# A change to a kernel

A Trainium2 kernel in raw Bass. Each change is traced through the code before it is run; then its result is given, and at the end why.

## The inputs

The reference program's inputs, by name, type and shape:

~~~text
x: float32 [128, 32, 256]
itok_B_1_198: int32 [128]
itok_Bx257_0_4111: int32 [128, 257]
itok_B_37_3939: int32 [128]
L0_cond_weights: float32 [200, 32, 32]
L1_cond_Wq: float32 [256, 256]
L1_cond_Wk: float32 [128, 256]
L1_cond_Wv: float32 [128, 256]
L1_cond_Wo: float32 [256, 256]
L1_cond_q_norm_scale: float32 [32]
L1_cond_k_norm_scale: float32 [32]
L1_cond_k_blocks: float32 [4112, 4, 16, 32]
L1_cond_v_blocks: float32 [4112, 4, 16, 32]
~~~

## The kernel

This version passes the check below. Parts that the changes do not touch are left out, as marked.

~~~python
import numpy as np
import concourse.bass as bass
from concourse import mybir
from contextlib import ExitStack
F32 = mybir.dt.float32
I32 = mybir.dt.int32
ALU = mybir.AluOpType
ACT = mybir.ActivationFunctionType
AX = mybir.AxisListType
P = 128
B, T, D = 128, 32, 256
H, G, HD = 8, 4, 32
H2 = H // G
HALF = HD // 2
BLOCK, WINDOW = 16, 128
NBLK = 257
# ... lines 17 to 21 left out
BW = G * BLOCK * HD
TOK = G * HD
TPS = P // T
NT = B // TPS
NG = NT // 2
SLOTS = 11
PADDED = 16
BACK = WINDOW // BLOCK
WR = 3
# ... lines 31 to 36 stand in the diff
TWO_PI_A, TWO_PI_B = 6.28125, 0.0019350051879882812
TWO_PI_C = float(2 * np.pi - TWO_PI_A - TWO_PI_B)
ROUND = float(1.5 * 2 ** 23)
PI_IN = 3.1415925
def constants():
# ... lines 42 to 44 left out
    row = lambda a: np.tile(np.asarray(a, np.float64).reshape(1, -1), (P, 1))
    parts = {
# ... lines 47 to 55 left out
        "eps": np.full((P, 1), EPS),
        "slot": row(np.arange(SLOTS)),
# ... lines 58 to 67 stand in the diff
        at[name] = (n, a.shape[1])
        n += a.shape[1]
    return np.concatenate([a.astype(np.float32) for a in parts.values()], axis=1), at
def build(nc, at, x, cond, table, kv_lens, l0_w, wq, wk, wv, wo, q_scale, k_scale, k_blocks, v_blocks, consts, out):
    with ExitStack() as ctx:
        def sb(name, cols, dt=F32):
            return ctx.enter_context(nc.sbuf_tensor(name, [P, cols], dt))
        def sem(name):
            return ctx.enter_context(nc.semaphore(name))
        l0_rows = nc.dram_tensor("l0_rows", (B, T * HD), F32, kind="Internal").ap()
        new_kv = nc.dram_tensor("new_kv", (B * T, 2 * TOK), F32, kind="Internal").ap()
        upd = [nc.dram_tensor(n, (NW, BW), F32, kind="Internal").ap() for n in ("updated_k", "updated_v")]
        X = sb("x_res", NT * D)
        Q = sb("q_rows", NT * D)
        CST = sb("consts", consts.shape[1])
        WO_T = sb("wo_t", H2 * D)
        WQ_T = sb("wq_t", 2 * D)[:, :]
        RSTD_Q = sb("rstd_q", NT * H)
        ROWS = sb("rows", 512)[:, :]
        small = sb("small", 520)
        ints = sb("ints", 120, I32)
        ARENA = sb("arena", 31744)
        def c(name, a=0, b=None):
            s, n = at[name]
            return CST[:, s + a:s + (n if b is None else b)]
        x3 = X[:, :].rearrange("p (j d) -> p j d", d=D)
        q3 = Q[:, :].rearrange("p (j d) -> p j d", d=D)
        used = [0]
        def cut(n):
            s = used[0]
            used[0] += n
            return small[:, s:s + n]
        kv_f, a_f, r_f = cut(1), cut(1), cut(1)
        slot_no, blk = cut(SLOTS), cut(PADDED)
        by_tile = cut(2 * NT)
        pos, hi, lo = cut(NT), cut(NT), cut(NT)
# ... lines 104 to 111 stand in the diff
            n_cols[0] += n
            return ints[:, s:s + n]
        kv_i, a_i, cond_i = icut(1), icut(1), icut(1)
        base_idx, win_idx = icut(WR), icut(WR * BLOCK)
        idx_cache, idx_upd = icut(NG), icut(NG)
# ... lines 117 to 132 stand in the diff
        A1 = R0 + 8192
        L0_W = region(A1, NT * HD).rearrange("p (j d) -> p j d", d=HD)
        W_DIAG = [region(A1 + 1024 + P * i, P) for i in range(8)]
        W_DIAG4 = [region(A1 + 1024 + 512 * i, 512).rearrange("p (j s d) -> p j s d", j=4, s=TPS) for i in range(2)]
# ... lines 137 to 172 stand in the diff
        cand_set, win_set, base_set, lhs_set, idx_ps, idx_set = (sem(n) for n in (
            "cand_set", "win_set", "base_set", "lhs_set", "idx_ps", "idx_set"))
        turned, kept_w, angles, sines, cosines, gains, tables_q, tables_k = (sem(n) for n in (
            "turned", "kept_w", "angles", "sines", "cosines", "gains", "tables_q", "tables_k"))
        l0_w_set, w_diag_set, l0_done, x1s_set, x1_kept, x1_turned, x1t_set, kv_done, kv_kept = (sem(n) for n in (
            "l0_w_set", "w_diag_set", "l0_done", "x1s_set", "x1_kept", "x1_turned", "x1t_set", "kv_done", "kv_kept"))
        k_squared, k_crossed, k_summed, k_added, k_root, k_roped, kv_stored = (sem(n) for n in (
            "k_squared", "k_crossed", "k_summed", "k_added", "k_root", "k_roped", "kv_stored"))
        xq_set, xq_turned, xqt_set, q_done, q_kept = (sem(n) for n in (
# ... lines 182 to 189 stand in the diff
        v_in = [sem(f"v_in{i}") for i in range(2)]
        kt_set, vt_set, q_scaled, qd_set, mask_set = (sem(n) for n in (
            "kt_set", "vt_set", "q_scaled", "qd_set", "mask_set"))
        scored, masked, probs, p_turned, p_kept, v_turned, v_kept = (sem(n) for n in (
# ... lines 194 to 197 left out
        KC, KN = 4, NT // 4
        QC, QN = 8, NT // 8
        def table_parts(cos_tab, sin_tab, g0):
            sin, cos = (a.rearrange("p (j f) -> p j f", f=HALF) for a in (ANG[1], ANG[2]))
            return [(tab[:, :, HALF * half:HALF * (half + 1)], trig,
# ... lines 203 to 208 stand in the diff
            sp.dma_start(kv_i, kv_lens.rearrange("(b o) -> b o", o=1)).then_inc(ints_in, 16)
            sp.dma_start(TBL_I, table).then_inc(ints_in, 16)
            sp.dma_start(CST[:, :], consts).then_inc(consts_in, 16)
# ... lines 212 to 239 stand in the diff
                    sp.wait_ge(y_set, 2 * g + b2 + 1)
                    sp.dma_start(out_tiles[bass.ds(2 * g + b2, 1)].rearrange("o p t -> p (o t)"),
                                 Y[b2]).then_inc(y_sent[b2], 16)
# ... lines 243 to 245 left out
        def _(pool):
            steps = [0]
            def link(ins):
                steps[0] += 1
                ins.then_inc(pool_step, 1)
                pool.wait_ge(pool_step, steps[0])
            pool.dma_start(cond_i, cond.rearrange("(b o) -> b o", o=1)).then_inc(cond_in, 16)
            pool.wait_ge(cond_in, 16)
            pool.indirect_dma_start(Q[:, 0:T * HD], None, l0_w.rearrange("s c d -> s (c d)"),
                                    bass.IndirectOffsetOnAxis(cond_i, 0), bounds_check=CONDS - 1,
# ... lines 256 to 263 stand in the diff
                wide = [P, 4, TPS, HD]
                pool.tensor_tensor(W_DIAG4[q % 2], L0_W[:, 4 * q:4 * q + 4, :].unsqueeze(2).to_broadcast(wide),
                                   c("same_quadrant").rearrange("p (s d) -> p s d", s=TPS).unsqueeze(1).to_broadcast(wide),
                                   ALU.mult).then_inc(w_diag_set, 1)
# ... lines 268 to 333 stand in the diff
                    pool.wait_ge(qd_set, n - 1)
                pool.tensor_tensor(QS[n % 2].rearrange("p (h d) -> p h d", d=HD),
# ... lines 336 to 346 left out
        def _(dve):
            steps = [0]
            def link(ins):
                steps[0] += 1
                ins.then_inc(dve_step, 1)
                dve.wait_ge(dve_step, steps[0])
# ... lines 353 to 362 left out
            link(dve.tensor_scalar(slot_no, c("slot"), a_f, -float(BACK), ALU.add, ALU.add))
            link(dve.tensor_scalar(slot_no, slot_no, 0.0, float(NBLK - 1), ALU.max, ALU.min))
            link(dve.memset(blk, SKIP))
            for s in range(SLOTS):
                dve.scalar_tensor_tensor(MATCHES[:, NBLK * s:NBLK * (s + 1)], c("column"), slot_no[:, s:s + 1], TBL,
                                         ALU.is_equal, ALU.mult, accum_out=blk[:, s:s + 1]).then_inc(dve_step, 1)
# ... lines 369 to 375 stand in the diff
            dve.wait_ge(spread_ps, 1)
            link(dve.tensor_scalar(pos, PS[6][:, 0:NT], c("t"), None, ALU.add))
# ... lines 378 to 398 left out
            dve.tensor_scalar(a2, a2, -2.0, 1.0, ALU.mult, ALU.add).then_inc(cosines, 1)
            dve.wait_ge(cosines, 1)
            for part in table_parts(COS_K, SIN_K, 2 * HD):
# ... lines 402 to 428 stand in the diff
            steps[0] += SLOTS
            dve.wait_ge(dve_step, steps[0])
# ... lines 431 to 435 left out
            place = c("seq_of_slot").unsqueeze(2).to_broadcast([P, 8, PADDED])
            link(dve.tensor_tensor(lhs[0], blk.unsqueeze(1).to_broadcast([P, 8, PADDED]), place, ALU.mult))
# ... lines 438 to 464 stand in the diff
                qt = q3[:, tiles, :].rearrange("p j (h d) -> p j h d", d=HD)
                ta, tb = (a.rearrange("p (j h d) -> p j h d", j=QN, h=H) for a in (TA, TB))
                wide = [P, QN, H, HD]
                dve.wait_ge(q_squared, n + 1)
                dve.tensor_reduce(ss, SQ.rearrange("p (h d) -> p h d", d=HD), AX.X, ALU.add).then_inc(q_summed, 1)
                dve.tensor_tensor(ta, qt, COS_Q[:, tiles, :].unsqueeze(2).to_broadcast(wide), ALU.mult).then_inc(dve_step, 1)
                for half in range(2):
                    dve.tensor_tensor(tb[:, :, :, HALF * half:HALF * (half + 1)],
                                      qt[:, :, :, HALF * (1 - half):HALF * (2 - half)],
                                      SIN_Q[:, tiles, HALF * half:HALF * (half + 1)].unsqueeze(2).to_broadcast([P, QN, H, HALF]),
                                      ALU.mult).then_inc(dve_step, 1)
                dve.wait_ge(dve_step, base + 4 * n + 3)
                dve.tensor_tensor(qt, ta, tb, ALU.add).then_inc(dve_step, 1)
                dve.wait_ge(q_root, n + 1)
# ... lines 479 to 501 stand in the diff
                dve.wait_ge(got[p], 16 * (g - p) + 32)
                cols = slice(BW // 2 * half, BW // 2 * (half + 1))
                dve.transpose(turned[p][:, cols].rearrange("p (g k o) -> p g o k", g=G // 2, o=BLOCK),
                              buf[p][:, cols].rearrange("p (g o d) -> p g o d", g=G // 2, d=HD)).then_inc(done, 1)
            unit = dve.alloc_register("units_scored")
            dve.reg_mov(unit, 0)
            def spread_q(n, b2):
                dve.wait_ge(q_scaled, n + 1)
                for rg in range(TPS):
                    ins = dve.transpose(QD[b2][T * rg:T * (rg + 1), :, T * rg:T * (rg + 1)],
                                        QS[b2][T * rg:T * (rg + 1), :].rearrange("p (h d) -> p h d", d=HD))
                ins.then_inc(qd_set, 1)
            def mask_lower(n):
                dve.tensor_scalar(LOWER, c("neg_dist"), lo[:, bass.ds(n, 1)], 0.0, ALU.add, ALU.max).then_inc(mask_set, 1)
            def mask(n, b2):
                dve.wait_ge(mask_set, 2 * n + 1)
                dve.scalar_tensor_tensor(MASK[b2], c("dist"), hi[:, bass.ds(n, 1)], LOWER, ALU.subtract, ALU.max).then_inc(mask_set, 1)
# ... lines 519 to 525 stand in the diff
                    dve.tensor_tensor_reduce(out=PR[b2][:, h, :], in0=PS[S_BANK[b2][g]][:, KEYS * h2:KEYS * (h2 + 1)],
                                             in1=MASK[b2], scale=1.0, scalar=HUGE, op0=ALU.add, op1=ALU.min,
                                             accum_out=NMAX[b2][:, h:h + 1]).then_inc(masked, 1)
# ... lines 529 to 545 left out
            def stage(n, m, i):
# ... lines 547 to 572 left out
                    scale_o(n - 2, b2)
                if new:
# ... lines 575 to 587 stand in the diff
                for m in range(4):
                    stage(4 * i + m, m, i)
# ... lines 590 to 592 left out
        def _(act):
# ... lines 594 to 616 left out
            def tiles8(k):
                for u in range(8):
                    j, slot = 8 * k + u, u % 2
                    static = isinstance(k, int)
                    turned_x1(j, slot)
                    if not static or j + 1 < NT:
                        stage_x1(j + 1, 1 - slot)
                        keep_x1(j + 1, 1 - slot)
                    if not static or j:
                        keep_kv(j - 1, 1 - slot)
            stage_x1(0, 0)
            keep_x1(0, 0)
            tiles8(0)
            with act.Fori(1, NT // 8 - 1) as k:
# ... lines 631 to 638 stand in the diff
            def keep_q(j, slot):
                act.wait_ge(q_done, j + 1)
                act.activation(Q[:, bass.ds(D * j, D)], PS[4 + slot][:, 0:D], ACT.Copy).then_inc(q_kept, 1)
            def root_q(n):
# ... lines 643 to 681 stand in the diff
                    act.wait_ge(masked, 8 * n + h + 1)
                    act.activation(PR[b2][:, h, :], PR[b2][:, h, :], ACT.Exp, bias=NMAX[b2][:, h:h + 1], scale=-1.0,
                                   accum_out=SUMS[b2][:, h:h + 1]).then_inc(probs, 1)
# ... lines 685 to 715 left out
        def _(pe):
# ... lines 717 to 723 left out
            for e in range(H2):
                for o in range(2):
                    ins = pe.transpose(PS[2][:, D * e + P * o:D * e + P * (o + 1)],
                                       W_RAW[:, 4 + o, P * e:P * (e + 1)], ident)
            ins.then_inc(turned, 1)
            pe.wait_ge(spread_rhs, 2)
            pe.matmul(PS[6][:, 0:2 * NT], c("token_of_seq"), by_tile, start=True, stop=True).then_inc(spread_ps, 1)
            pe.wait_ge(diag_set, 4)
            pe.matmul(PS[7][:, :], c("ones"), DIAG, start=True, stop=True).then_inc(rows_ps, 1)
            def layer0(k, u):
# ... lines 734 to 739 stand in the diff
                    pe.wait_ge(x1s_set, j + 1)
                    for half in range(2):
                        ins = pe.transpose(PS[2 + slot][:, P * half:P * (half + 1)], X1S[slot][:, P * half:P * (half + 1)], ident)
# ... lines 743 to 759 stand in the diff
            ins.then_inc(idx_ps, 1)
# ... lines 761 to 778 stand in the diff
                ago = S_AGO[b2][g]
                if not isinstance(n, int) or 4 * n + g >= ago:
                    pe.wait_ge(masked, 8 * n + 2 * (g - ago + 1))
                for h2 in range(H2):
                    ins = pe.matmul(PS[S_BANK[b2][g]][:, KEYS * h2:KEYS * (h2 + 1)], QD[b2][:, H2 * g + h2, :],
# ... lines 784 to 867 left out
    ins = {
        "x": x, "cond": itok_B_1_198, "table": itok_Bx257_0_4111, "kv_lens": itok_B_37_3939, "l0_w": L0_cond_weights,
        "wq": L1_cond_Wq, "wk": L1_cond_Wk, "wv": L1_cond_Wv, "wo": L1_cond_Wo,
        "q_scale": L1_cond_q_norm_scale, "k_scale": L1_cond_k_norm_scale,
        "k_blocks": L1_cond_k_blocks, "v_blocks": L1_cond_v_blocks, "consts": table,
    }
# ... lines 874 to 879 left out
~~~

## The check

Each version is built for the chip and then run in the instruction-level simulator with its race detector on. The run must end, and the outputs must be finite and agree with the reference within bounds. A version can fail by a data race, a semaphore race, a deadlock, NaN or inf, wrong values, a read of memory that it has not written, or a refusal by the build. The simulator fills memory that was never written with NaN and refuses most reads of bytes that still belong to an earlier tile. The race detector takes semaphore waits and drains, with what follows from them, as order. Queue order serves between TensorE's matmuls and transposes, except in the row-tile case below; on another engine it does not order a compute instruction's write after an earlier compute instruction's read, whatever the distance. It also counts as data races, when nothing orders them, two engines on one PSUM bank and 32-partition quadrant, reads included; two matmuls from different row tiles of one tiling mode into one bank and quadrant; and two Pool instructions in which different Q7 cores both read or both write the same 16 partitions, the cores being counted from each operand's start partition. A wait on an engine's compute instruction covers its earlier compute instructions. Most reads of SBUF or PSUM bytes last written under another tensor's name are refused, padding included.

## Change 1, to the kernel above

~~~diff
--- before.py
+++ after.py
@@ -31,6 +31,8 @@
 KEYS = SLOTS * BLOCK
 CH = KEYS // 2
 NW = WR * B
+SPREAD = (0, 2, 1)
+ORDER = (2, 0, 1)
 SKIP = 65536.0
 BIG = float(2.0 ** 100)
 HUGE = 3.0e38
@@ -58,10 +60,10 @@
         "column": row(np.arange(NBLK)),
         "inv_freq": row(1.0 / np.float32(THETA) ** (np.arange(HALF, dtype=np.float32) / np.float32(HALF))),
         "off": row(np.arange(BLOCK)),
-        "first_token": row(T * np.arange(B) + 1),
+        "first_code": row(T * np.arange(B) + BLOCK + 1),
         "dist": row(dist * BIG),
         "neg_dist": row(-dist * BIG),
-        "writer": row(np.arange(NW) + 1),
+        "writer": row([B * j + b + 1 for j in SPREAD for b in range(B)]),
     }
     at, n = {}, 0
     for name, a in parts.items():
@@ -104,8 +106,8 @@
         qk_gain = cut(4 * HD)
         match, miss = cut(SLOTS), cut(SLOTS)
         ss, sd = cut(HD), cut(HD)
-        won = small[:, 460:508]
-        assert used[0] <= 460
+        won, won_whole = cut(WR * BLOCK), cut(WR)
+        assert used[0] <= 520
         n_cols = [0]
         def icut(n):
             s = n_cols[0]
@@ -117,16 +119,10 @@
         def region(s, n):
             return ARENA[:, s:s + n]
         BASE = [[region(4096 * j + 2048 * kv, BW) for kv in range(2)] for j in range(WR)]
-        W_RAW = region(0, 1536).rearrange("p (o d) -> p o d", d=D)
-        TBL_I = ARENA[:, 1536:1536 + NBLK].bitcast(I32)
-        TBL = region(1536 + NBLK, NBLK)
-        ANG = [region(2050 + 512 * i, NT * HALF) for i in range(3)]
-        EQ = region(3586, WR * NW)
-        JUNK = region(4738, NW)
-        DIAG = region(5122, 512)
-        CAND = region(5634, WR * BLOCK * B).rearrange("p (o j b) -> p o j b", j=WR, b=B)
-        MATCHES = region(5634, SLOTS * NW)
-        LHS = [region(5634 + 4224 + P * i, P) for i in range(2)]
+        W_RAW = region(8192, 1536).rearrange("p (o d) -> p o d", d=D)
+        TBL_I = ARENA[:, 9728:9728 + NBLK].bitcast(I32)
+        TBL = region(9728 + NBLK, NBLK)
+        ANG = [region(10242 + 512 * i, NT * HALF) for i in range(3)]
         R0 = 12288
         MERGE = [region(R0 + 4096 * j, BLOCK * 2 * TOK) for j in range(WR)]
         ROW = region(R0, NT * 2 * TOK).rearrange("p (j c) -> p j c", c=2 * TOK)
@@ -137,36 +133,46 @@
         W_KV = region(A1 + 2048, 2 * D).rearrange("p (c n) -> p c n", c=2)
         X1S = [region(A1 + 2560 + D * i, D) for i in range(2)]
         X1T = [region(A1 + 3072 + D * i, D) for i in range(2)]
-        SS_K, SD_K = region(A1 + 3584, NT * G), region(A1 + 3584 + NT * G, NT * G)
         SQ, TA, TB = (region(24576 + 1024 * i, 1024) for i in range(3))
+        DIAG = SQ[:, 0:512]
+        JUNK = [region(25600 + 2 * B * i, 2 * B) for i in range(8)]
         TABS = [region(27648 + 1024 * i, NT * HD).rearrange("p (j d) -> p j d", d=HD) for i in range(4)]
         COS_Q, SIN_Q, COS_K, SIN_K = TABS
-        XQS = [region(29696 + D * i, D) for i in range(2)]
-        XQT = [region(30208 + D * i, D) for i in range(2)]
-        KG = [region(2048 * i, BW) for i in range(2)]
-        VG = [region(4096 + 2048 * i, BW) for i in range(2)]
-        KT = [region(8192 + 2048 * i, BW) for i in range(2)]
-        VT = [region(12288 + 2048 * i, BW) for i in range(2)]
-        PR = [region(16384 + H * KEYS * i, H * KEYS).rearrange("p (h k) -> p h k", k=KEYS) for i in range(2)]
-        PT = [region(19200 + 2048 * i, 2048) for i in range(2)]
-        VR = [region(23296 + 1024 * i, 1024) for i in range(2)]
-        QD = [region(25344 + 1024 * i, 1024).rearrange("p (h n) -> p h n", n=P) for i in range(2)]
-        AT = [region(27392 + D * i, D) for i in range(2)]
-        RB = region(27904, D)
-        Y = [region(28160 + D * i, D) for i in range(2)]
-        R32 = [region(28672 + D * i, D) for i in range(2)]
-        QS = [region(29184 + D * i, D) for i in range(2)]
-        MASK = [region(29696 + KEYS * i, KEYS) for i in range(2)]
-        LOWER = region(30048, KEYS)
-        NMAX = [region(30224 + H * i, H) for i in range(2)]
-        SUMS = [region(30240 + H * i, H) for i in range(2)]
+        SS_K, SD_K = RSTD_Q[:, 0:NT * G], RSTD_Q[:, NT * G:2 * NT * G]
+        def spare(at_, n):
+            return Q[:, T * HD + at_:T * HD + at_ + n]
+        MATCHES = spare(0, SLOTS * NW)
+        CAND = spare(0, BLOCK * 2 * B).rearrange("p (o j b) -> p o j b", j=2, b=B)
+        COVERS = spare(4224, BLOCK * B).rearrange("p (o b) -> p o b", b=B)
+        EQ = spare(4224, WR * NW)
+        LHS = [spare(4224 + WR * NW + P * i, P) for i in range(2)]
+        CODE = spare(4224 + 2048, WR * B)
+        XQS = sb("xq_now", D)[:, :]
+        XQT = [sb(f"xq_turned{i}", D)[:, :] for i in range(2)]
+        KG = [region(24576, BW), region(28672, BW)]
+        VG = [region(26624, BW), region(0, BW)]
+        KT = [region(12288, BW), region(2048, BW)]
+        VT = [region(14336, BW), region(4096, BW)]
+        PR = [region(6144 + H * KEYS * i, H * KEYS).rearrange("p (h k) -> p h k", k=KEYS) for i in range(2)]
+        QD = [region(8960 + 1024 * i, 1024).rearrange("p (h n) -> p h n", n=P) for i in range(2)]
+        AT = [region(11008 + D * i, D) for i in range(2)]
+        R32 = [region(11520 + D * i, D) for i in range(2)]
+        RB = region(12032, D)
+        PT = [region(16384 + 2048 * i, 2048) for i in range(2)]
+        VR = [region(20480 + 1024 * i, 1024) for i in range(2)]
+        Y = [region(22528 + D * i, D) for i in range(2)]
+        QS = [region(23040 + D * i, D) for i in range(2)]
+        MASK = [region(23552 + KEYS * i, KEYS) for i in range(2)]
+        LOWER = region(23904, KEYS)
+        NMAX = [region(24080 + H * i, H) for i in range(2)]
+        SUMS = [region(24096 + H * i, H) for i in range(2)]
         PS = [ctx.enter_context(nc.psum_tensor(f"bank{i}", [P, 512], F32)) for i in range(8)]
         S_BANK = ((0, 1, 2, 0), (1, 2, 0, 1))
         S_AGO = ((2, 2, 5, 3), (3, 3, 3, 3))
         O_PS, R_PS, Y_PS = PS[6][:, 0:D], PS[7][:, 0:D], PS[7][:, D:2 * D]
         consts_in, ints_in, w_in, gain_in, l0_got, l0_kept, l0_in = (sem(n) for n in (
             "consts_in", "ints_in", "w_in", "gain_in", "l0_got", "l0_kept", "l0_in"))
-        x_in, cond_in = sem("x_in"), sem("cond_in")
+        x_in, cond_in = [sem(f"x_in{n}") for n in range(4)], sem("cond_in")
         dve_step, pool_step, act_step = sem("dve_step"), sem("pool_step"), sem("act_step")
         spread_rhs, spread_ps, diag_set, rows_ps, rows_set = (sem(n) for n in (
             "spread_rhs", "spread_ps", "diag_set", "rows_ps", "rows_set"))
@@ -182,8 +188,9 @@
             "xq_set", "xq_turned", "xqt_set", "q_done", "q_kept"))
         base_in = [sem(f"base_in{j}") for j in range(WR)]
         won_in = [sem(f"won_in{j}") for j in range(WR)]
-        laid_k, laid_v, merged_k, merged_v, upd_stored = (sem(n) for n in (
-            "laid_k", "laid_v", "merged_k", "merged_v", "upd_stored"))
+        laid_k, laid_v, laid_v2, merged_k, merged_v = (sem(n) for n in (
+            "laid_k", "laid_v", "laid_v2", "merged_k", "merged_v"))
+        upd_stored = [sem(f"upd_stored{j}") for j in range(WR)]
         q_squared, q_summed, q_root, q_rstd = (sem(n) for n in ("q_squared", "q_summed", "q_root", "q_rstd"))
         cleared = sem("cleared")
         k_in = [sem(f"k_in{i}") for i in range(2)]
@@ -203,6 +210,14 @@
                      qk_gain[:, g0 + g:g0 + g + HALF].unsqueeze(1).to_broadcast([P, NT, HALF]))
                     for tab, half, trig, g in ((cos_tab, 0, cos, 0), (cos_tab, 1, cos, HALF),
                                                (sin_tab, 0, sin, HD + HALF), (sin_tab, 1, sin, 0))]
+        def lay(copy, merge, base, kv, done, *more):
+            copy(merge.rearrange("p (o c) -> p o c", o=BLOCK)[:, :, TOK * kv:TOK * (kv + 1)]
+                 .rearrange("p o (g d) -> p g o d", g=G),
+                 base[kv].rearrange("p (g o d) -> p g o d", g=G, o=BLOCK), *more).then_inc(done, 1)
+        def lay_back(copy, base, merge, kv, done, *more):
+            copy(base[kv].rearrange("p (g o d) -> p g o d", g=G, o=BLOCK),
+                 merge.rearrange("p (o c) -> p o c", o=BLOCK)[:, :, TOK * kv:TOK * (kv + 1)]
+                 .rearrange("p o (g d) -> p g o d", g=G), *more).then_inc(done, 1)
         block = ctx.enter_context(nc.Block())
         @block.sync
         def _(sp):
@@ -212,28 +227,29 @@
             sp.dma_start(W_RAW[:, 0:2, :], wq.rearrange("(o p) d -> p o d", p=P)).then_inc(w_in, 16)
             sp.dma_start(W_RAW[:, 2, :], wk).then_inc(w_in, 16)
             sp.dma_start(W_RAW[:, 3, :], wv).then_inc(w_in, 16)
+            sp.wait_ge(l0_got, 16)
+            sp.dma_start(l0_rows, Q[:, 0:T * HD]).then_inc(l0_kept, 16)
+            sp.dma_start(qk_gain[:, 0:HD], q_scale.rearrange("(o d) -> o d", o=1).to_broadcast([P, HD])).then_inc(gain_in, 16)
+            sp.dma_start(qk_gain[:, 2 * HD:3 * HD], k_scale.rearrange("(o d) -> o d", o=1).to_broadcast([P, HD])).then_inc(gain_in, 16)
             for o in range(2):
                 for e in range(H2):
                     sp.dma_start(W_RAW[:, 4 + o, P * e:P * (e + 1)].rearrange("p (g d) -> p g d", d=HD),
                                  wo[P * o:P * (o + 1), :].rearrange("p (g e d) -> p e g d", e=H2, d=HD)[:, e]).then_inc(w_in, 16)
-            sp.dma_start(qk_gain[:, 0:HD], q_scale.rearrange("(o d) -> o d", o=1).to_broadcast([P, HD])).then_inc(gain_in, 16)
-            sp.dma_start(qk_gain[:, 2 * HD:3 * HD], k_scale.rearrange("(o d) -> o d", o=1).to_broadcast([P, HD])).then_inc(gain_in, 16)
-            sp.wait_ge(l0_got, 16)
-            sp.dma_start(l0_rows, Q[:, 0:T * HD]).then_inc(l0_kept, 16)
             x_tiles = x.rearrange("(j s) c t -> (s c) j t", s=TPS)
-            for n in range(2):
-                sp.dma_start(x3[:, 16 * n:16 * n + 16, :], x_tiles[:, 16 * n:16 * n + 16, :]).then_inc(x_in, 16)
-            sp.wait_ge(l0_kept, 16)
-            sp.dma_start(L0_W, l0_rows.rearrange("(j s) (c d) -> (s c) j d", s=TPS, d=HD)).then_inc(l0_in, 16)
+            for n in range(4):
+                if n == 1:
+                    sp.wait_ge(l0_kept, 16)
+                    sp.dma_start(L0_W, l0_rows.rearrange("(j s) (c d) -> (s c) j d", s=TPS, d=HD)).then_inc(l0_in, 16)
+                sp.dma_start(x3[:, 8 * n:8 * n + 8, :], x_tiles[:, 8 * n:8 * n + 8, :]).then_inc(x_in[n], 16)
             for n in range(KC):
                 sp.wait_ge(k_roped, n + 1)
                 sp.dma_start(new_kv.rearrange("(j p) c -> p j c", p=P)[:, KN * n:KN * (n + 1), :],
                              ROW[:, KN * n:KN * (n + 1), :]).then_inc(kv_stored, 16)
-            for j in range(WR):
-                sp.wait_ge(merged_k, j + 1)
-                sp.dma_start(upd[0][P * j:P * (j + 1), :], BASE[j][0]).then_inc(upd_stored, 16)
-                sp.wait_ge(merged_v, j + 1)
-                sp.dma_start(upd[1][P * j:P * (j + 1), :], BASE[j][1]).then_inc(upd_stored, 16)
+            for i, j in enumerate(ORDER):
+                sp.wait_ge(merged_k, i + 1)
+                sp.dma_start(upd[0][P * j:P * (j + 1), :], BASE[j][0]).then_inc(upd_stored[j], 16)
+                sp.wait_ge(merged_v, i + 1)
+                sp.dma_start(upd[1][P * j:P * (j + 1), :], BASE[j][1]).then_inc(upd_stored[j], 16)
             out_tiles = out.rearrange("(j s) c t -> j (s c) t", s=TPS)
             with sp.Fori(0, NG) as g:
                 for b2 in range(2):
@@ -256,8 +272,10 @@
                                     oob_is_err=False).then_inc(l0_got, 16)
             pool.wait_ge(l0_in, 16)
             pool.wait_ge(consts_in, 16)
-            pool.tensor_tensor(L0_W, L0_W, c("eye_t").unsqueeze(1).to_broadcast([P, NT, HD]), ALU.add).then_inc(l0_w_set, 1)
-            pool.wait_ge(l0_w_set, 1)
+            def add_eye(n):
+                pool.tensor_tensor(L0_W[:, 8 * n:8 * n + 8, :], L0_W[:, 8 * n:8 * n + 8, :],
+                                   c("eye_t").unsqueeze(1).to_broadcast([P, 8, HD]), ALU.add).then_inc(l0_w_set, 1)
+                pool.wait_ge(l0_w_set, n + 1)
             def w_diag(q):
                 if q >= 2:
                     pool.wait_ge(l0_done, 4 * (q - 1))
@@ -268,66 +286,78 @@
             def table_q(n):
                 pool.tensor_tensor(*table_parts(COS_Q, SIN_Q, 0)[n], ALU.mult).then_inc(tables_q, 1)
             def key_squares(n):
-                tiles = slice(KN * n, KN * (n + 1))
-                k = ROW[:, tiles, 0:TOK]
+                k = ROW[:, KN * n:KN * (n + 1), 0:TOK]
                 pool.wait_ge(kv_kept, KN * (n + 1))
                 if n:
                     pool.wait_ge(k_summed, n)
                 pool.tensor_tensor(SQ.rearrange("p (j c) -> p j c", c=TOK), k, k, ALU.mult).then_inc(k_squared, 1)
-                if n:
-                    pool.wait_ge(k_added, n)
-                k4 = k.rearrange("p j (g d) -> p j g d", d=HD)
-                tb = TB.rearrange("p (j g d) -> p j g d", g=G, d=HD)
-                for half in range(2):
-                    pool.tensor_tensor(tb[:, :, :, HALF * half:HALF * (half + 1)],
-                                       k4[:, :, :, HALF * (1 - half):HALF * (2 - half)],
-                                       SIN_K[:, tiles, HALF * half:HALF * (half + 1)].unsqueeze(2)
-                                       .to_broadcast([P, KN, G, HALF]), ALU.mult).then_inc(k_crossed, 1)
-            for q in range(8):
-                w_diag(q)
-                if q == 1:
-                    pool.wait_ge(cosines, 1)
-                    pool.wait_ge(gains, 1)
-                if q in (2, 3, 4, 5):
-                    table_q(q - 2)
-                if q == 5:
-                    pool.wait_ge(tables_k, 4)
-                    key_squares(0)
-            for n in range(1, KC):
-                key_squares(n)
-            pool.wait_ge(win_set, 1)
-            pool.wait_ge(base_set, 1)
-            pool.wait_ge(idx_set, 2)
-            for j in range(WR):
+            def get_base(j):
                 for kv, cache in enumerate((k_blocks, v_blocks)):
                     pool.indirect_dma_start(BASE[j][kv], None, cache.rearrange("n g o d -> n (g o d)"),
                                             bass.IndirectOffsetOnAxis(base_idx[:, j:j + 1], 0),
                                             bounds_check=CACHE - 1, oob_is_err=False).then_inc(base_in[j], 16)
+            for q in range(8):
+                if q % 2 == 0:
+                    add_eye(q // 2)
+                w_diag(q)
+                if q == 1:
+                    pool.wait_ge(base_set, 1)
+                    get_base(0)
+                    get_base(1)
+                    pool.wait_ge(cosines, 1)
+                    pool.wait_ge(gains, 1)
+                if q in (2, 3):
+                    table_q(2 * q - 4)
+                    table_q(2 * q - 3)
+                if q == 4:
+                    pool.wait_ge(kept_w, 5)
+                    pool.wait_ge(tables_k, 4)
+                    pool.wait_ge(tables_q, 4)
+                    get_base(2)
+                if q == 5:
+                    key_squares(0)
+            for n in range(1, KC - 1):
+                key_squares(n)
+            pool.wait_ge(base_in[2], 32)
+            pool.wait_ge(kv_done, NT)
+            lay(pool.tensor_copy, MERGE[2], BASE[2], 1, laid_v2)
+            pool.wait_ge(win_set, 1)
             pool.wait_ge(kv_stored, 16 * KC)
-            for j in range(WR):
-                pool.wait_ge(laid_k, j + 1)
-                pool.wait_ge(laid_v, j + 1)
+            for i, j in enumerate(ORDER):
+                pool.wait_ge(laid_k, i + 1)
+                if i:
+                    pool.wait_ge(laid_v, i)
+                else:
+                    pool.wait_ge(laid_v2, 1)
                 for o in range(BLOCK):
                     pool.indirect_dma_start(MERGE[j][:, 2 * TOK * o:2 * TOK * (o + 1)], None, new_kv,
                                             bass.IndirectOffsetOnAxis(win_idx[:, BLOCK * j + o:BLOCK * j + o + 1], 0),
                                             bounds_check=B * T - 1, oob_is_err=False).then_inc(won_in[j], 16)
-            pool.wait_ge(upd_stored, 16 * 2 * WR)
-            for i in range(2):
-                pool.memset(KG[i], 0.0).then_inc(cleared, 1)
-                pool.memset(VG[i], 0.0).then_inc(cleared, 1)
-            pool.wait_ge(cleared, 4)
-            def gather(g, buf, got, cache, new):
+            def gather_cache(g, buf, got, cache):
                 pool.indirect_dma_start(buf[g % 2], None, cache.rearrange("n g o d -> n (g o d)"),
                                         bass.IndirectOffsetOnAxis(idx_cache[:, g:g + 1], 0),
                                         bounds_check=CACHE - 1, oob_is_err=False).then_inc(got[g % 2], 16)
+            def gather_new(g, buf, got, new):
                 pool.wait_ge(got[g % 2], 32 * (g // 2) + 16)
                 pool.indirect_dma_start(buf[g % 2], None, new,
                                         bass.IndirectOffsetOnAxis(idx_upd[:, g:g + 1], 0),
                                         bounds_check=NW - 1, oob_is_err=False).then_inc(got[g % 2], 16)
+            def gather(g, buf, got, cache, new):
+                gather_cache(g, buf, got, cache)
+                gather_new(g, buf, got, new)
             keys, values = (KG, k_in, k_blocks, upd[0]), (VG, v_in, v_blocks, upd[1])
+            pool.wait_ge(idx_set, 2)
+            pool.wait_ge(cleared, 3)
+            gather_cache(0, *keys[:3])
+            gather_cache(0, *values[:3])
+            gather_cache(1, *keys[:3])
+            pool.wait_ge(cleared, 4)
+            gather_cache(1, *values[:3])
+            for j in range(WR):
+                pool.wait_ge(upd_stored[j], 32)
             for g in range(2):
-                gather(g, *keys)
-                gather(g, *values)
+                for what in (keys, values):
+                    gather_new(g, what[0], what[1], what[3])
             pool.wait_ge(q_rstd, QC)
             for n in range(NT):
                 if n >= 2:
@@ -369,7 +399,7 @@
             steps[0] += SLOTS
             dve.wait_ge(dve_step, steps[0])
             for j in range(WR):
-                dve.tensor_scalar(DIAG[:, B * j:B * (j + 1)], c("ident"), blk[:, BACK + j:BACK + j + 1], None,
+                dve.tensor_scalar(DIAG[:, B * j:B * (j + 1)], c("ident"), blk[:, BACK + SPREAD[j]:BACK + SPREAD[j] + 1], None,
                                   ALU.mult).then_inc(diag_set, 1)
             dve.tensor_scalar(DIAG[:, NW:NW + B], c("ident"), r_f, None, ALU.mult).then_inc(diag_set, 1)
             dve.tensor_copy(base_idx, blk[:, BACK:BACK + WR]).then_inc(base_set, 1)
@@ -402,27 +432,45 @@
                 dve.tensor_tensor(*part, ALU.mult).then_inc(tables_k, 1)
             dve.wait_ge(rows_set, 1)
             per_off = [P, BLOCK, B]
-            r_row = ROWS[:, NW:NW + B].unsqueeze(1).to_broadcast(per_off)
-            first, second, third = (CAND[:, :, j, :] for j in range(WR))
-            link(dve.tensor_tensor(third, c("off").unsqueeze(2).to_broadcast(per_off), r_row, ALU.subtract))
-            link(dve.tensor_tensor(second, third, c("first_token").unsqueeze(1).to_broadcast(per_off), ALU.add))
-            link(dve.scalar_tensor_tensor(first, third, 0.0, second, ALU.is_ge, ALU.mult))
-            link(dve.tensor_scalar(second, second, float(2 * BLOCK), None, ALU.add))
-            link(dve.scalar_tensor_tensor(third, third, 0.0, second, ALU.is_lt, ALU.mult))
-            link(dve.tensor_scalar(second, second, float(BLOCK), None, ALU.subtract))
+            r_row = ROWS[:, NW:NW + B]
+            codes = [CODE[:, B * j:B * (j + 1)] for j in range(WR)]
+            dve.tensor_tensor(COVERS, c("off").unsqueeze(2).to_broadcast(per_off),
+                              r_row.unsqueeze(1).to_broadcast(per_off), ALU.is_ge).then_inc(dve_step, 1)
+            steps[0] += 1
+            link(dve.tensor_tensor(codes[0], c("first_code"), r_row, ALU.subtract))
+            for j in (1, 2):
+                dve.tensor_scalar(codes[j], codes[0], float(BLOCK * j), None, ALU.add).then_inc(dve_step, 1)
+            steps[0] += 2
+            dve.wait_ge(dve_step, steps[0])
+            dve.tensor_tensor(CAND[:, :, 0, :], COVERS, codes[0].unsqueeze(1).to_broadcast(per_off), ALU.mult).then_inc(dve_step, 1)
+            steps[0] += 1
+            link(dve.scalar_tensor_tensor(CAND[:, :, 1, :], COVERS, 0.0, codes[2].unsqueeze(1).to_broadcast(per_off),
+                                          ALU.is_equal, ALU.mult))
             for j in range(WR):
                 dve.tensor_scalar(EQ[:, NW * j:NW * (j + 1)], ROWS[:, 0:NW], blk[:, BACK + j:BACK + j + 1], None,
                                   ALU.is_equal).then_inc(dve_step, 1)
             steps[0] += WR
             dve.wait_ge(dve_step, steps[0])
+            first = steps[0]
+            def last_writer(n, same, codes_, to):
+                if n >= len(JUNK):
+                    dve.wait_ge(dve_step, first + n - len(JUNK) + 1)
+                dve.tensor_tensor_reduce(out=JUNK[n % len(JUNK)][:, 0:codes_.shape[-1]], in0=same, in1=codes_, scale=1.0,
+                                         scalar=0.0, op0=ALU.mult, op1=ALU.max, accum_out=to).then_inc(dve_step, 1)
             for j in range(WR):
                 for o in range(BLOCK):
-                    link(dve.tensor_tensor_reduce(
-                        out=JUNK, in0=EQ[:, NW * j:NW * (j + 1)], in1=CAND[:, o, :, :].rearrange("p j b -> p (j b)"),
-                        scale=1.0, scalar=0.0, op0=ALU.mult, op1=ALU.max,
-                        accum_out=won[:, BLOCK * j + o:BLOCK * j + o + 1]))
-            link(dve.tensor_scalar(JUNK[:, 0:WR * BLOCK], won, 0.0, SKIP, ALU.is_equal, ALU.mult))
-            dve.scalar_tensor_tensor(win_idx, won, -1.0, JUNK[:, 0:WR * BLOCK], ALU.add, ALU.add).then_inc(win_set, 1)
+                    last_writer(BLOCK * j + o, EQ[:, NW * j:NW * j + 2 * B], CAND[:, o, :, :].rearrange("p j b -> p (j b)"),
+                                won[:, BLOCK * j + o:BLOCK * j + o + 1])
+            for j in range(WR):
+                last_writer(WR * BLOCK + j, EQ[:, NW * j + 2 * B:NW * (j + 1)], codes[1], won_whole[:, j:j + 1])
+            steps[0] = first + WR * (BLOCK + 1)
+            dve.wait_ge(dve_step, steps[0])
+            won3 = won.rearrange("p (j o) -> p j o", o=BLOCK)
+            link(dve.tensor_tensor(won3, won3, won_whole.unsqueeze(2).to_broadcast([P, WR, BLOCK]), ALU.max))
+            nobody = JUNK[0][:, 0:WR * BLOCK]
+            link(dve.tensor_scalar(nobody, won, 0.0, SKIP, ALU.is_equal, ALU.mult))
+            link(dve.tensor_tensor(won3, won3, c("off").unsqueeze(1).to_broadcast([P, WR, BLOCK]), ALU.add))
+            dve.scalar_tensor_tensor(win_idx, won, -float(BLOCK + 1), nobody, ALU.add, ALU.add).then_inc(win_set, 1)
             for s in range(SLOTS):
                 dve.scalar_tensor_tensor(MATCHES[:, NW * s:NW * (s + 1)], ROWS[:, 0:NW], blk[:, s:s + 1], c("writer"),
                                          ALU.is_equal, ALU.mult).then_inc(dve_step, 1)
@@ -438,27 +486,35 @@
             link(dve.tensor_scalar(miss, match, 0.0, SKIP, ALU.is_equal, ALU.mult))
             link(dve.scalar_tensor_tensor(blk[:, 0:SLOTS], match, -1.0, miss, ALU.add, ALU.add))
             dve.tensor_tensor(lhs[1], blk.unsqueeze(1).to_broadcast([P, 8, PADDED]), place, ALU.mult).then_inc(lhs_set, 1)
+            for n in range(KC):
+                tiles = slice(KN * n, KN * (n + 1))
+                k4 = ROW[:, tiles, 0:TOK].rearrange("p j (g d) -> p j g d", d=HD)
+                ta, tb = (a.rearrange("p (j g d) -> p j g d", g=G, d=HD) for a in (TA, TB))
+                dve.wait_ge(kv_kept, KN * (n + 1))
+                dve.tensor_tensor(ta, k4, COS_K[:, tiles, :].unsqueeze(2).to_broadcast([P, KN, G, HD]),
+                                  ALU.mult).then_inc(dve_step, 1)
+                for half in range(2):
+                    dve.tensor_tensor(tb[:, :, :, HALF * half:HALF * (half + 1)],
+                                      k4[:, :, :, HALF * (1 - half):HALF * (2 - half)],
+                                      SIN_K[:, tiles, HALF * half:HALF * (half + 1)].unsqueeze(2)
+                                      .to_broadcast([P, KN, G, HALF]), ALU.mult).then_inc(dve_step, 1)
+                steps[0] += 3
+                dve.wait_ge(k_squared, n + 1)
+                dve.tensor_reduce(SS_K[:, HD * n:HD * (n + 1)], SQ.rearrange("p (h d) -> p h d", d=HD), AX.X,
+                                  ALU.add).then_inc(k_summed, 1)
+                dve.wait_ge(dve_step, steps[0])
+                link(dve.tensor_tensor(k4, ta, tb, ALU.add))
+            for n, (a, b) in enumerate(((0, KC - 1), (KC - 1, KC))):
+                dve.wait_ge(k_root, n + 1)
+                link(dve.reciprocal(SD_K[:, HD * a:HD * b], SD_K[:, HD * a:HD * b]))
+                for m in range(a, b):
+                    k4 = ROW[:, KN * m:KN * (m + 1), 0:TOK].rearrange("p j (g d) -> p j g d", d=HD)
+                    dve.tensor_tensor(k4, k4, SD_K[:, HD * m:HD * (m + 1)].rearrange("p (j g) -> p j g", g=G)
+                                      .unsqueeze(3).to_broadcast([P, KN, G, HD]), ALU.mult).then_inc(k_roped, 1)
+            dve.wait_ge(k_roped, KC)
             dve.wait_ge(idx_ps, 1)
             dve.tensor_copy(idx_cache, PS[6][:, 0:NG]).then_inc(idx_set, 1)
             dve.tensor_copy(idx_upd, PS[6][:, NG:2 * NG]).then_inc(idx_set, 1)
-            for n in range(KC):
-                k4 = ROW[:, KN * n:KN * (n + 1), 0:TOK].rearrange("p j (g d) -> p j g d", d=HD)
-                wide = [P, KN, G, HD]
-                dve.wait_ge(k_squared, n + 1)
-                dve.tensor_reduce(SS_K[:, HD * n:HD * (n + 1)], SQ.rearrange("p (h d) -> p h d", d=HD), AX.X,
-                                  ALU.add).then_inc(k_summed, 1)
-                link(dve.tensor_tensor(TA.rearrange("p (j g d) -> p j g d", g=G, d=HD), k4,
-                                       COS_K[:, KN * n:KN * (n + 1), :].unsqueeze(2).to_broadcast(wide), ALU.mult))
-                dve.wait_ge(k_crossed, 2 * n + 2)
-                dve.tensor_tensor(k4, TA.rearrange("p (j g d) -> p j g d", g=G, d=HD),
-                                  TB.rearrange("p (j g d) -> p j g d", g=G, d=HD), ALU.add).then_inc(k_added, 1)
-                dve.wait_ge(k_added, n + 1)
-            dve.wait_ge(k_root, 1)
-            link(dve.reciprocal(SD_K, SD_K))
-            for n in range(KC):
-                k4 = ROW[:, KN * n:KN * (n + 1), 0:TOK].rearrange("p j (g d) -> p j g d", d=HD)
-                dve.tensor_tensor(k4, k4, SD_K[:, HD * n:HD * (n + 1)].rearrange("p (j g) -> p j g", g=G)
-                                  .unsqueeze(3).to_broadcast([P, KN, G, HD]), ALU.mult).then_inc(k_roped, 1)
             base = steps[0]
             def rotate_q(n):
                 tiles = bass.ds(QN * n, QN)
@@ -479,23 +535,21 @@
                 dve.reciprocal(RSTD_Q[:, bass.ds(QN * H * n, QN * H)], sd).then_inc(q_rstd, 1)
                 dve.wait_ge(dve_step, base + 4 * n + 4)
             dve.wait_ge(tables_q, 4)
-            rotate_q(0)
-            rotate_q(1)
             dve.wait_ge(kv_stored, 16 * KC)
-            for j in range(WR):
+            for j in ORDER[1:]:
                 dve.wait_ge(base_in[j], 32)
-                dve.tensor_copy(MERGE[j].rearrange("p (o c) -> p o c", o=BLOCK)[:, :, TOK:2 * TOK]
-                                .rearrange("p o (g d) -> p g o d", g=G),
-                                BASE[j][1].rearrange("p (g o d) -> p g o d", g=G, o=BLOCK)).then_inc(laid_v, 1)
-            with dve.Fori(2, QC) as n:
+                lay(dve.tensor_copy, MERGE[j], BASE[j], 1, laid_v)
+            with dve.Fori(0, QC) as n:
                 rotate_q(n)
             steps[0] = base + 4 * QC
-            for j in range(WR):
+            for i, buf in enumerate((KG[0], VG[0], KG[1])):
+                dve.memset(buf, 0.0).then_inc(cleared, 1)
+            for j in ORDER:
                 dve.wait_ge(won_in[j], 16 * BLOCK)
-                dve.tensor_copy(BASE[j][1].rearrange("p (g o d) -> p g o d", g=G, o=BLOCK),
-                                MERGE[j].rearrange("p (o c) -> p o c", o=BLOCK)[:, :, TOK:2 * TOK]
-                                .rearrange("p o (g d) -> p g o d", g=G)).then_inc(merged_v, 1)
-            dve.wait_ge(upd_stored, 16 * 2 * WR)
+                lay_back(dve.tensor_copy, BASE[j], MERGE[j], 1, merged_v)
+            dve.wait_ge(upd_stored[ORDER[1]], 32)
+            dve.memset(VG[1], 0.0).then_inc(cleared, 1)
+            dve.wait_ge(upd_stored[ORDER[0]], 32)
             for b2 in range(2):
                 link(dve.memset(QD[b2], 0.0))
             def turn(buf, turned, got, done, g, p, half):
@@ -519,7 +573,7 @@
             def lower(n, b2, g):
                 dve.wait_ge(mask_set, 2 * n + 2)
                 dve.reg_add(unit, unit, 1)
-                dve.wait_ge(upd_stored, 16 * 2 * WR)
+                dve.wait_ge(cleared, 4)
                 dve.wait_ge(scored, unit)
                 for h2 in range(H2):
                     h = H2 * g + h2
@@ -575,13 +629,14 @@
                     lower(n, b2, 3)
                 if more:
                     turn(*turn_args, g + 1, 1 - p, 1)
+            dve.wait_ge(merged_k, 1)
+            mask_lower(0)
+            mask(0, 0)
+            spread_q(0, 0)
             for half in range(2):
                 turn(KG, KT, k_in, kt_set, 0, 0, half)
             for half in range(2):
                 turn(VG, VT, v_in, vt_set, 0, 0, half)
-            spread_q(0, 0)
-            mask_lower(0)
-            mask(0, 0)
             for n in range(4):
                 stage(n, n, 0)
             with dve.Fori(1, NT // 4 - 1) as i:
@@ -631,8 +686,20 @@
                 tiles8(k)
             tiles8(NT // 8 - 1)
             keep_kv(NT - 1, 1)
-            def stage_xq(j, slot):
-                act.activation(XQS[slot], X[:, bass.ds(D * j, D)], ACT.Copy).then_inc(xq_set, 1)
+            act.wait_ge(k_summed, KC - 1)
+            act.activation(SD_K[:, 0:HD * (KC - 1)], SS_K[:, 0:HD * (KC - 1)], ACT.Sqrt, bias=c("eps"),
+                           scale=1.0 / HD).then_inc(k_root, 1)
+            act.wait_ge(kv_kept, NT)
+            act.activation(SQ.rearrange("p (j c) -> p j c", c=TOK), ROW[:, KN * (KC - 1):NT, 0:TOK],
+                           ACT.Square).then_inc(k_squared, 1)
+            act.wait_ge(base_in[2], 32)
+            act.wait_ge(kv_done, NT)
+            lay(act.activation, MERGE[2], BASE[2], 0, laid_k, ACT.Copy)
+            act.wait_ge(k_summed, KC)
+            act.activation(SD_K[:, HD * (KC - 1):], SS_K[:, HD * (KC - 1):], ACT.Sqrt, bias=c("eps"),
+                           scale=1.0 / HD).then_inc(k_root, 1)
+            def stage_xq(j):
+                act.activation(XQS, X[:, bass.ds(D * j, D)], ACT.Copy).then_inc(xq_set, 1)
             def turned_xq(j, slot):
                 act.wait_ge(xq_turned, j + 1)
                 act.activation(XQT[slot], PS[2 + slot][:, 0:D], ACT.Copy).then_inc(xqt_set, 1)
@@ -643,39 +710,39 @@
                 act.wait_ge(q_summed, n + 1)
                 act.activation(sd, ss, ACT.Sqrt, bias=c("eps"), scale=1.0 / HD).then_inc(q_root, 1)
             def chunk_q(n):
+                static = isinstance(n, int)
                 for u in range(QN):
                     j, slot = QN * n + u, u % 2
                     turned_xq(j, slot)
-                    if not isinstance(j, int) or j + 1 < NT:
-                        stage_xq(j + 1, 1 - slot)
-                    if u:
+                    if not static or j + 1 < NT:
+                        stage_xq(j + 1)
+                    if not static or j:
                         keep_q(j - 1, 1 - slot)
-                keep_q(QN * n + QN - 1, 1)
+                    if u == 0 and (not static or n):
+                        square_q(n - 1)
+            def square_q(n):
                 if not isinstance(n, int) or n:
                     root_q(n - 1)
                 act.wait_ge(q_kept, QN * n + QN)
                 act.activation(SQ, Q[:, bass.ds(QN * D * n, QN * D)], ACT.Square).then_inc(q_squared, 1)
             act.wait_ge(x1_kept, NT)
-            act.wait_ge(k_added, KC)
-            act.activation(SD_K, SS_K, ACT.Sqrt, bias=c("eps"), scale=1.0 / HD).then_inc(k_root, 1)
-            stage_xq(0, 0)
+            act.wait_ge(idx_ps, 1)
+            stage_xq(0)
             chunk_q(0)
+            act.wait_ge(kv_stored, 16 * KC)
+            for j in ORDER[1:]:
+                act.wait_ge(base_in[j], 32)
+                lay(act.activation, MERGE[j], BASE[j], 0, laid_k, ACT.Copy)
             chunk_q(1)
-            act.wait_ge(kv_stored, 16 * KC)
-            for j in range(WR):
-                act.wait_ge(base_in[j], 32)
-                act.activation(MERGE[j].rearrange("p (o c) -> p o c", o=BLOCK)[:, :, 0:TOK]
-                               .rearrange("p o (g d) -> p g o d", g=G),
-                               BASE[j][0].rearrange("p (g o d) -> p g o d", g=G, o=BLOCK), ACT.Copy).then_inc(laid_k, 1)
             with act.Fori(2, QC - 1) as n:
                 chunk_q(n)
             chunk_q(QC - 1)
+            keep_q(NT - 1, 1)
+            square_q(QC - 1)
             root_q(QC - 1)
-            for j in range(WR):
+            for j in ORDER:
                 act.wait_ge(won_in[j], 16 * BLOCK)
-                act.activation(BASE[j][0].rearrange("p (g o d) -> p g o d", g=G, o=BLOCK),
-                               MERGE[j].rearrange("p (o c) -> p o c", o=BLOCK)[:, :, 0:TOK]
-                               .rearrange("p o (g d) -> p g o d", g=G), ACT.Copy).then_inc(merged_k, 1)
+                lay_back(act.activation, BASE[j], MERGE[j], 0, merged_k, ACT.Copy)
             def exps(n, b2, g):
                 for h2 in range(H2):
                     h = H2 * g + h2
@@ -734,6 +801,11 @@
                 if u % 4 == 0:
                     pe.wait_ge(w_diag_set, 2 * k + u // 4 + 1)
                 pe.matmul(PS[u % 2][:, 0:D], W_DIAG[u % 8], X[:, bass.ds(D * (8 * k + u), D)], start=True, stop=True).then_inc(l0_done, 1)
+            def project_kv(slot):
+                for half in range(2):
+                    ins = pe.matmul(PS[4 + slot][:, 0:D], X1T[slot][:, P * half:P * (half + 1)], W_KV[:, half, :],
+                                    start=(half == 0), stop=(half == 1))
+                ins.then_inc(kv_done, 1)
             def tiles8(k):
                 for u in range(8):
                     j, slot = 8 * k + u, u % 2
@@ -743,17 +815,17 @@
                     ins.then_inc(x1_turned, 1)
                     if not isinstance(k, int) or j + 1 < NT:
                         layer0(k, u + 1)
-                    pe.wait_ge(x1t_set, j + 1)
-                    for half in range(2):
-                        ins = pe.matmul(PS[4 + slot][:, 0:D], X1T[slot][:, P * half:P * (half + 1)], W_KV[:, half, :],
-                                        start=(half == 0), stop=(half == 1))
-                    ins.then_inc(kv_done, 1)
-            pe.wait_ge(x_in, 32)
+                    if not isinstance(k, int) or j:
+                        project_kv(1 - slot)
             pe.wait_ge(kept_w, 5)
+            pe.wait_ge(x_in[0], 16)
             layer0(0, 0)
-            with pe.Fori(0, NT // 8 - 1) as k:
+            tiles8(0)
+            with pe.Fori(1, NT // 8 - 1) as k:
                 tiles8(k)
             tiles8(NT // 8 - 1)
+            pe.wait_ge(x1t_set, NT)
+            project_kv(1)
             pe.wait_ge(lhs_set, 1)
             for i in range(2):
                 ins = pe.matmul(PS[6][:, NG * i:NG * (i + 1)], LHS[i], c("in_group"), start=True, stop=True)
@@ -761,18 +833,22 @@
             def turn_xq(j, slot):
                 pe.wait_ge(xq_set, j + 1)
                 for half in range(2):
-                    ins = pe.transpose(PS[2 + slot][:, P * half:P * (half + 1)], XQS[slot][:, P * half:P * (half + 1)], ident)
+                    ins = pe.transpose(PS[2 + slot][:, P * half:P * (half + 1)], XQS[:, P * half:P * (half + 1)], ident)
                 ins.then_inc(xq_turned, 1)
-            def project_q(j, slot):
-                pe.wait_ge(xqt_set, j + 1)
+            def project_q(slot):
                 for half in range(2):
                     ins = pe.matmul(PS[4 + slot][:, 0:D], XQT[slot][:, P * half:P * (half + 1)],
                                     WQ_T[:, D * half:D * (half + 1)], start=(half == 0), stop=(half == 1))
                 ins.then_inc(q_done, 1)
-            with pe.Fori(0, NT // 2) as i:
+            turn_xq(0, 0)
+            turn_xq(1, 1)
+            project_q(0)
+            with pe.Fori(1, NT // 2) as i:
                 for u in range(2):
                     turn_xq(2 * i + u, u)
-                    project_q(2 * i + u, u)
+                    project_q(1 - u)
+            pe.wait_ge(xqt_set, NT)
+            project_q(1)
             def keys_of(buf, g, b2):
                 return buf[:, 512 * g + 256 * b2:512 * g + 256 * b2 + KEYS]
             def score(n, b2, p, g):
~~~

### Trace

1. The diff, in order.
- Constants: `SPREAD`, `ORDER`; `first_code`; a permuted `writer`.
- `small`: `won` and `won_whole` are now cut.
- Arena: `W_RAW`, `TBL`, `ANG` move onto BASE[2]. DIAG and JUNK go onto SQ/TA/TB, and SS_K/SD_K onto RSTD_Q. MATCHES, CAND, COVERS, EQ, LHS, CODE go onto Q. The attention buffers are relaid.
- Semaphores: `x_in` becomes four; `laid_v2` and three `upd_stored` are new.
- SP: DMA order changes; x comes in four pieces of 8 tiles.
- Pool: `add_eye` in quarters, early base gathers, key squares for three chunks, split gathers.
- DVE: new winner search, key rotation, memsets.
- ACT: key root in two parts, last squares, early lays, pipelined query.
- PE: `project_kv` and `project_q` are skewed.

2. `small`: 3 + 11 + 16 + 64 + 96 + 128 + 22 + 64 = 404, plus 48 + 3 = 455 columns. The tensor has 520, and the assertion allows 520. Closed.

3. Are the winner codes right? `first_code - r` is 32b + 17 - r. Adding o and subtracting 17 gives 32b + o - r, the token of the first block. Blocks 1 and 2 add 16 and 32. ROWS holds slots 0, 2, 1; CAND carries codes 0 and 2, and the tail of EQ meets `codes[1]`. For r = 0, COVERS is 1 everywhere, so block 2 yields nothing. Smallest code: 17 - 15 = 2, so 0 still means nobody. A nobody entry becomes at least 65519, beyond 4095. `writer` is permuted by the same SPREAD. Closed.

4. Q scratch. MATCHES is Q columns 1024 to 5248; COVERS is 5248 to 7296, EQ 5248 to 6400, LHS 6400 to 6656, CODE 7296 to 7680, all below 8192. EQ overwrites COVERS only after the `link` that covers both CAND writes. MATCHES overwrites CAND after `first + 51`, and there are 48 + 3 searches. JUNK slot 0 is reused at n = 8 after `first + 1`. ACT writes Q by `keep_q` only after `idx_ps`, which follows `lhs_set` and PE's reads of LHS. Closed.

5. BASE[2] is 8192 to 12288, over W_RAW, TBL and ANG. `get_base(2)` follows `kept_w` 5, `tables_k` 4, `tables_q` 4 and `base_set`. MERGE[2], 20480 to 24576, lies over L0_W, W_DIAG, W_KV, X1S and X1T. Both first lays wait `kv_done` 32, which follows PE's reads and, through `w_diag_set`, Pool's reads of L0_W. Closed.

6. x loads. SP now issues:
`sp.dma_start(x3[:, 8 * n:8 * n + 8, :], ...).then_inc(x_in[n], 16)`.
Piece 0 is tiles 0-7, piece 1 tiles 8-15, piece 2 tiles 16-23, piece 3 tiles 24-31. Each has its own semaphore. The removed line is `pe.wait_ge(x_in, 32)`, which covered both halves. The replacement is `pe.wait_ge(x_in[0], 16)`.
Who waits for `x_in[1]`, `[2]` and `[3]`? `layer0(k, u)` is fully printed: at u % 4 == 0 it waits `w_diag_set`, then `pe.matmul(PS[u % 2][:, 0:D], W_DIAG[u % 8], X[:, bass.ds(D * (8 * k + u), D)], ...)`.
First trips: u = 0 reads tile 0, covered by `x_in[0]`. In `tiles8(0)`, u = 6 calls `layer0(0, 7)`, tile 7, also covered. At u = 7 it calls `layer0(0, 8)`, tile 8, X columns 2048 to 2304, written by piece 1. The waits met are `w_diag_set` at 2·0 + 2 + 1 = 3 and `x1s_set` 8.

7. Could another chain order piece 1 before that matmul? `w_diag_set` 3 comes from Pool's `w_diag(2)`, which stands behind Pool's waits on `cond_in`, `l0_in`, `consts_in`, `l0_w_set`, `base_set`, `cosines`, `gains` and `l0_done`. `l0_in` is the completion of the L0_W DMA, issued just before piece 1 on the same queue. An earlier DMA's completion does not cover a later one: the Trainium skill's page "DMA: Bandwidth & Descriptors" states that completion is not FIFO per issuing engine and that the completion semaphore is the ordering available. `x1s_set` comes from ACT, working on results of earlier tiles. The printed Pool and DVE changes name no `x_in`. Some ACT and DVE lines are left out, but they are unchanged; in the old code `x_in` was one semaphore, so an old `wait_ge(x_in, ...)` kept there would now be handed a list, and no unchanged line could index it usefully. Nothing printed closes the question.

8. Middle and last trips. k = 1, u = 7 calls `layer0(1, 8)` and reads tile 16, piece 2. k = 2, u = 7 reads tile 24, piece 3. The last trip reads up to tile 31. All 24 tiles after the eighth lack a completion wait. Timing may make the data present, since w_diag work takes a while, but that is not order. `keep_x1` on ACT also writes those X columns, unordered with the DMAs.

9. KV skew. `project_kv(1 - slot)` at j follows `x1s_set` j + 1, which ACT raises after the X1T copy of j - 1. `keep_kv(j - 1)` waits for that product, and PE does not need it first. The tail waits `x1t_set` 32. Closed.

10. Query skew. XQS has one buffer, and `stage_xq(j + 1)` follows `xq_turned` j + 1. `project_q(0)` after `turn_xq(1, 1)` follows `xq_set` 2, later on ACT than the XQT copy of tile 0. PS[4] is rewritten for tile 2 after `xq_set` 4, which is behind `keep_q(0)`. Closed.

11. Key chunks. Pool squares 0-2; ACT squares chunk 3 after `k_summed` 3, so the `k_squared` increments are ordered. Reciprocals wait `k_root` 1 and 2. `k_roped` 4 precedes reuse of RSTD_Q. Closed.

12. Attention layout. KG[0], VG[0], KG[1] cover SQ, TA, TB, COS_Q, SIN_Q, COS_K; their memsets follow the last `q_root` and `dve_step` waits. VG[1] is BASE[0][0], cleared after `upd_stored[0]` 32. QD lies in BASE[2] and waits `upd_stored[2]` 32. LOWER and MASK, in MERGE[2], follow `merged_k` 1 and the DVE's own merge. Keys reach `turn` only through `gather_new`, behind all three `upd_stored`. Closed.

13. Weighing. One fault stands: tiles 8 to 31 of X are read by PE, and rewritten by ACT, with no wait on the DMAs that load them. It holds on every schedule for the race detector. If a load were late, the same place would read unwritten bytes, but pieces 1 to 3 are issued early beside the diagonal building, so the data race is the likelier first report.

Verdict before the run: it fails with a data race (chance of passing: 5 in 100).

### Result

The version failed with a data race.

~~~text
RaceCondition: Single-core race (core 0)
READ(x_res) without proper synchronization with prior op WRITE(x_res) that updates x_in1 to 16, but this READ only waited on x_in1 >= 0. The prior op is SDMA packets on HWDGE queue of SP (qSPDynamicHW) engines 0,1,2,3,4,5,6,7,8,9,10,11,12,13,14,15 (#15 on engine 0).
Prior Instruction I-69 :  SP DMACopy out=[dt.float32@x_res_set+2048:[[8192, 128], [256, 8], [1, 256]]] in=[dt.float32@in_x_set+262144:[[256, 128], [32768, 8], [1, 256]]] queue=qSPDynamicHW mode=Copy oob_is_err=True cce_op=AluOpType.bypass single_packet=False ant_dge_precooked=True  update:S[x_in1]+=16
Current Instruction I-2695 :  PE Matmult wait:S[w_diag_set]>=3 out=[dt.float32@bank0_set:[[512, 128], [1, 256]]] in=[dt.float32@x_res_set+2048:[[8192, 128], [1, 256]], dt.float32@arena_set+21504:[[31744, 128], [1, 128]]] start_tensor_calc=True stop_tensor_calc=True tile_size=(128, 128) tile_position=(0, 0)  update:S[l0_done]++1
~~~

## Trying a fix

Steps 6 to 8 found this fault. I-69 fills `x_res` from column 2048 and raises `x_in1`; I-2695, after `w_diag_set` 3, reads tile 8 there. PE needs completion waits for pieces 1, 2 and 3 before `layer0` reaches tiles 8, 16 and 24.

~~~diff
--- before.py
+++ after.py
@@ -815,4 +815,6 @@
                     ins.then_inc(x1_turned, 1)
                     if not isinstance(k, int) or j + 1 < NT:
+                        if isinstance(k, int) and j + 1 == 8:
+                            pe.wait_ge(x_in[1], 16)
                         layer0(k, u + 1)
                     if not isinstance(k, int) or j:
@@ -822,4 +824,6 @@
             layer0(0, 0)
             tiles8(0)
+            for n in (2, 3):
+                pe.wait_ge(x_in[n], 16)
             with pe.Fori(1, NT // 8 - 1) as k:
                 tiles8(k)
~~~

The static first trip waits for `x_in[1]` just before tile 8; the other two waits stand before the loop, whose register cannot index a list of semaphores. ACT follows through `l0_done`, so its writes to X are ordered too. SP issues these loads after `l0_kept` alone, which needs nothing from PE, so no deadlock arises. The remaining risk is a second fault in the large relaid schedule, partly behind left-out lines. Chance of passing: 82 in 100.

The patched version passed the check.

The run confirms that the added waits close the race; it was not run on a chip, and no hunk was tested alone. The patch cures the fault. It waits earlier than the reads need: pieces 2 and 3 are awaited before the loop, though tile 9 comes next and piece 2 starts at tile 16. That ACT's writes "follow through `l0_done`" guesses at left-out lines. Loads 1 to 3 do not stand behind "`l0_kept` alone": SP also has `sp.wait_ge(l0_got, 16)` above them, and the Pool gather that raises it needs nothing from PE either.

## Why change 1 failed

A read of bytes that a DMA writes must be ordered after that DMA's completion, and a wait for the full count of its completion semaphore gives this order; the Trainium skill's page "DMA: Bandwidth & Descriptors" says that once the full increment has arrived, the data has landed. Before the change, `pe.wait_ge(x_in, 32)` counted both loads of X before the first matmul that reads X.

A chip would be exposed too: only the full increment proves that the data landed, so a late piece would let PE read stale X.

The trace in hindsight. The trace's forecast was right. Steps 6 and 7 decided it, and they hold: the first names the tile and the waits met, the second finds no other chain in the printed code. Step 7 rested partly on left-out ACT and DVE lines, and the message settles its doubt for piece 1. Steps 8 and 13 say that ACT rewrites those X columns; the body of `keep_x1` is left out, so that is a guess which the result does not test. Step 9 also leans on unprinted ACT bodies. Pieces 2 and 3 lack a wait in the printed code as step 8 says, though the message names only piece 1. The patched version waits for all three and passed.

To carry over. When one load is split into pieces with separate semaphores, find for each piece the first reader on each engine and a wait for its full count that is ordered before that read. Trace a prefetching loop to the call that first reads past the piece's boundary, here `layer0(0, 8)`.
